# A change to a kernel

A Trainium2 kernel in raw Bass. Each change is traced through the code before it is run; then its result is given, and at the end why.

## The inputs

From the reference program:

~~~python
kernel_name = 'mk_adj_resnorm_d2_adj_r2_9432c3'
~~~

The reference program's inputs, by name, type and shape:

~~~text
x: float32 [5120, 64]
adj: float32 [5120, 5120]
L0_gnn_W_u: float32 [64, 64]
L0_gnn_diag_u: float32 [2048]
L0_gnn_par_u: float32 [2]
L0_gnn_W_i: float32 [64, 64]
L0_gnn_diag_i: float32 [3072]
L0_gnn_par_i: float32 [2]
L0_gnn_ln_gamma: float32 [64]
L0_gnn_ln_beta: float32 [64]
L1_gnn_W: float32 [64, 64]
L1_gnn_b: float32 [64]
~~~

## The kernel

This version passes the check below.

~~~python
import concourse.bass as bass
from concourse import mybir
from contextlib import ExitStack
N = 5120
F = 64
P = 128
NB = N // P
JW = 512
JB = JW // P
NJ = N // JW
CB = 4
NQ = NB // CB
GB = 8
NG = NB // GB
RES = 2
USERS = 2048 // P
HS = NG * JB
T_STEPS = 16
TURN_T = 17
EPS = 1e-5
NORMS = [("h", 0)] + [v for g in range(1, NG) for v in (("h", g), ("y", g - 1))] + [("y", NG - 1)]
ROOT_AFTER = [9, 12, 14, 16, 18, 19]
WARM = 4
MAIN_STEPS = 8
def build(nc, x, adj, W_u, diag_u, par_u, W_i, diag_i, par_i, gamma, beta, W1, b1, out):
    f32 = mybir.dt.float32
    bf16 = mybir.dt.bfloat16
    ALU = mybir.AluOpType
    ACT = mybir.ActivationFunctionType
    AX = mybir.AxisListType.X
    x_rows = x.rearrange("(b p) f -> p b f", p=P)
    out_rows = out.rearrange("(b p) f -> p b f", p=P)
    adj_rows = adj.rearrange("(b p) j -> p b j", p=P)
    ctx = ExitStack()
    with ctx:
        def sb(name, shape, dt=f32):
            return ctx.enter_context(nc.sbuf_tensor(name, shape, dt))
        def sem(name):
            return ctx.enter_context(nc.semaphore(name))
        tile = [[sb(f"adj_{s}_{q}", [P, CB, JW]) for q in range(NQ)] for s in range(RES)]
        WB = CB // RES
        wide = [tile[m % RES][m // RES][:, :, :].rearrange("p b j -> p (b j)").rearrange("p (b j) -> p b j", b=WB)
                for m in range(RES * NQ)]
        X = sb("X", [P, NB, F])
        E = sb("E", [P, NB, F])
        T = [sb(f"T{i}", [P, JB, F + 1]) for i in range(2)]
        adjT = [[sb(f"adjT{h}_{i}", [P, JW]) for i in range(2)] for h in range(2)]
        turn = [sb(f"turn{i}", [P, JW]) for i in range(2)]
        xT = adjT[0][1]
        Y = [sb(f"Y{i}", [P, GB, F]) for i in range(2)]
        C = sb("C", [P, GB, F])
        SQ = sb("SQ", [P, GB, F])
        ident = sb("ident", [P, P])
        fold = sb("fold", [P, F])
        fold_t = sb("fold_t", [P, F + 1])
        zeros = sb("zeros", [P, 512], bf16)
        Wd = sb("Wd", [P, 3, 2 * F])
        gamma_b = sb("gamma_b", [P, F])
        beta_b = sb("beta_b", [P, F])
        bias_b = sb("bias_b", [P, F])
        par = sb("par", [P, 4])
        par2 = sb("par2", [P, 2])
        diag = sb("diag", [NB, P])
        scale = sb("scale", [P, NB])
        deg = sb("deg", [P, NB])
        dinv = sb("dinv", [P, NB])
        mask = sb("mask", [P, NB])
        rsum = sb("rsum", [P, GB])
        var = sb("var", [P, GB])
        std = sb("std", [P, GB])
        rstd = sb("rstd", [P, GB])
        h_rstd = [sb(f"h_rstd{i}", [P, GB]) for i in range(2)]
        bank = [ctx.enter_context(nc.psum_tensor(f"bank{i}", [P, 512], f32)) for i in range(8)]
        half = [slice(0, F), slice(F, 2 * F)]
        t_acc = bank[5]
        t_turn = bank[5][:, 0:JB * (F + 1)].rearrange("p (b f) -> p b f", f=F + 1)
        h_turn = bank[5][:, :].rearrange("p (b f) -> p b f", f=F)
        o_turn = [bank[4 + i][:, 0:JB * F].rearrange("p (b f) -> p b f", f=F) for i in range(2)]
        tr = [bank[6], bank[7]]
        xT_ps = bank[6]
        xw_ps = bank[7][:, :].rearrange("p (b f) -> p b f", f=F)
        x_loaded = [sem(f"x_loaded{g}") for g in range(NG)]
        consts_loaded = sem("consts_loaded")
        weights_loaded = sem("weights_loaded")
        adj_loaded = [[sem(f"adj_loaded_{s}_{q}") for q in range(NQ)] for s in range(RES)]
        chunk_used = sem("chunk_used")
        chunk_swept = sem("chunk_swept")
        out_stored = [sem(f"out_stored{i}") for i in range(2)]
        pool_chain = sem("pool_chain")
        weights_zeroed = sem("weights_zeroed")
        ident_ready = sem("ident_ready")
        fold_ready = sem("fold_ready")
        zeros_ready = sem("zeros_ready")
        ones_ready = sem("ones_ready")
        diagT_done = sem("diagT_done")
        xT_done = sem("xT_done")
        xT_ready = sem("xT_ready")
        xw_done = sem("xw_done")
        e_ready = sem("e_ready")
        z_ready = sem("z_ready")
        residual_ready = sem("residual_ready")
        t_done = sem("t_done")
        tT_ready = sem("tT_ready")
        t_turned = sem("t_turned")
        t_ready = sem("t_ready")
        tr_done = [sem(f"tr_done{i}") for i in range(2)]
        adjT_ready = [sem(f"adjT_ready{i}") for i in range(2)]
        h_done = sem("h_done")
        hT_ready = sem("hT_ready")
        h_turned = sem("h_turned")
        h_read = sem("h_read")
        h_squared = sem("h_squared")
        h_rstd_ready = sem("h_rstd_ready")
        var_ready = sem("var_ready")
        root_ready = sem("root_ready")
        normed = sem("normed")
        x1_ready = sem("x1_ready")
        dinv_sum = sem("dinv_sum")
        dinv_root = sem("dinv_root")
        acc_done = sem("acc_done")
        oT_ready = sem("oT_ready")
        o_turned = sem("o_turned")
        o_read = sem("o_read")
        o_centred = sem("o_centred")
        o_squared = sem("o_squared")
        o_var = sem("o_var")
        o_root = sem("o_root")
        out_ready = sem("out_ready")
        dve_chain = sem("dve_chain")
        finish_chain = sem("finish_chain")
        def feat(v, n=GB):
            return v[:, :].unsqueeze(1).to_broadcast([P, n, F])
        def rows(v, n=GB, f=F):
            return v.unsqueeze(2).to_broadcast([P, n, f])
        block = ctx.enter_context(nc.Block())
        @block.sync
        def _(sp):
            def load(s, q, J):
                sp.dma_start(tile[s][q][:, :, :], adj_rows[:, q * CB:(q + 1) * CB, bass.ds(J * JW, JW)])\
                  .then_inc(adj_loaded[s][q], 16)
            for p in range(RES):
                for q in range(NQ):
                    load(p, q, RES + p)
                    if p == 0 and q == 0:
                        sp.wait_ge(weights_loaded, 16 * 6)
                        sp.wait_ge(consts_loaded, 16 * 7)
            with sp.Fori(0, (NJ - 2 * RES) // RES) as it:
                for s in range(RES):
                    for q in range(NQ):
                        sp.wait_ge(chunk_used, (it * RES + s) * NQ + q + 1)
                        load(s, q, it * RES + (2 * RES + s))
            for s in range(RES):
                for q in range(NQ):
                    sp.wait_ge(chunk_used, (NJ - 2 * RES + s) * NQ + q + 1)
                    load(s, q, s)
            for k in range(1, NJ // RES):
                for m in range(RES * NQ):
                    if k == 1 and m >= RES * (NQ - 1):
                        sp.wait_ge(acc_done, m - RES * (NQ - 1) + 1)
                    elif k == 1:
                        sp.wait_ge(chunk_swept, m + 1)
                    else:
                        sp.wait_ge(chunk_swept, RES * (NQ - 1) + (k - 2) * RES * NQ + m + 1)
                    sp.dma_start(wide[m], adj_rows[:, m * WB:(m + 1) * WB, k * RES * JW:(k + 1) * RES * JW])\
                      .then_inc(adj_loaded[m % RES][m // RES], 16)
        @block.gpsimd
        def _(pool):
            chain = [0]
            def link(ins):
                chain[0] += 1
                ins.then_inc(pool_chain, 1)
                pool.wait_ge(pool_chain, chain[0])
            def put(v, value, pattern, base):
                return nc.gpsimd.affine_select(out=v, in_=v, compare_op=ALU.not_equal, fill=value,
                                               base=base, pattern=pattern, channel_multiplier=1)
            nc.gpsimd.memset(Wd[:, :, :], 0.0).then_inc(weights_zeroed, 1)
            link(nc.gpsimd.memset(ident[:, :], 0.0))
            put(ident[:, :], 1.0, [[-1, P]], 0).then_inc(ident_ready, 1)
            nc.gpsimd.memset(E[:, :, F - 1:F], 1.0).then_inc(ones_ready, 1)
            nc.gpsimd.memset(zeros[:, :], 0.0).then_inc(zeros_ready, 1)
            link(nc.gpsimd.memset(fold[:, :], 0.0))
            link(put(fold[:, :], 1.0, [[-1, F]], 0))
            put(fold[:, :], 1.0, [[-1, F]], -F).then_inc(fold_ready, 1)
            link(nc.gpsimd.memset(fold_t[:, :], 0.0))
            link(nc.gpsimd.memset(fold_t[:, F - 1:F], -1.0))
            for h in range(2):
                link(put(fold_t[:, 0:F - 1], 1.0, [[-1, F - 1]], -h * F))
                link(put(fold_t[:, F - 1:F], 0.0, [[0, 1]], -(h * F + F - 1)))
                put(fold_t[:, F:F + 1], 1.0, [[0, 1]], -(h * F + F - 1)).then_inc(fold_ready, 1)
                pool.wait_ge(fold_ready, 2 + h)
            pool.wait_ge(consts_loaded, 16 * 7)
            for g in range(NG):
                pool.wait_ge(e_ready, g + 1)
                Xg = X[:, g * GB:(g + 1) * GB, :]
                link(nc.gpsimd.tensor_scalar(Xg, Xg, 2.0, None, ALU.mult))
                nc.gpsimd.tensor_tensor(Xg, Xg, feat(beta_b), ALU.add).then_inc(residual_ready, 1)
            def norm_h(g):
                Yg = Y[g % 2][:, :, :]
                pool.wait_ge(h_read, g + 1)
                nc.gpsimd.tensor_tensor(SQ[:, :, :], Yg, Yg, ALU.mult).then_inc(h_squared, 1)
                pool.wait_ge(h_rstd_ready, g + 1)
                link(nc.gpsimd.tensor_tensor(Yg, Yg, rows(h_rstd[g % 2][:, :]), ALU.mult))
                link(nc.gpsimd.tensor_tensor(Yg, Yg, feat(gamma_b), ALU.mult))
                if g == 0:
                    pool.wait_ge(residual_ready, NG)
                nc.gpsimd.tensor_tensor(Yg, Yg, X[:, g * GB:(g + 1) * GB, :], ALU.add).then_inc(normed, 1)
            for g in range(NG):
                norm_h(g)
        @block.scalar
        def _(act):
            for g in range(NG):
                act.dma_start(X[:, g * GB:(g + 1) * GB, :], x_rows[:, g * GB:(g + 1) * GB, :])\
                   .then_inc(x_loaded[g], 16)
                if g == 0:
                    act.dma_start(diag[0:USERS, :], diag_u.rearrange("(b p) -> b p", p=P)).then_inc(consts_loaded, 16)
                    act.dma_start(diag[USERS:NB, :], diag_i.rearrange("(b p) -> b p", p=P)).then_inc(consts_loaded, 16)
                    act.dma_start(par[:, 0:2], par_u.unsqueeze(0).to_broadcast([P, 2])).then_inc(consts_loaded, 16)
                    act.dma_start(par[:, 2:4], par_i.unsqueeze(0).to_broadcast([P, 2])).then_inc(consts_loaded, 16)
                    act.wait_ge(weights_zeroed, 1)
                    for i, w in enumerate((W_u, W_i, W1)):
                        for r in range(2):
                            act.dma_start(Wd[r * F:(r + 1) * F, i, r * F:(r + 1) * F], w)\
                               .then_inc(weights_loaded, 16)
            for v, d in ((gamma_b, gamma), (beta_b, beta), (bias_b, b1)):
                act.dma_start(v[:, :], d.unsqueeze(0).to_broadcast([P, F])).then_inc(consts_loaded, 16)
            def copy_xT(n):
                act.wait_ge(xT_done, n + 1)
                nc.scalar.activation(xT[:, :], xT_ps[:, :], ACT.Copy).then_inc(xT_ready, 1)
            def copy_adjT(h, step, n):
                act.wait_ge(tr_done[h], step * HS + (n + 1))
                nc.scalar.activation(adjT[h][n % 2][:, :], tr[h][:, :], ACT.Copy).then_inc(adjT_ready[h], 1)
            for g in range(NG):
                copy_xT(g)
            with act.Fori(0, MAIN_STEPS) as step:
                for n in range(HS):
                    copy_adjT(0, step, n)
            for n in range(HS):
                copy_adjT(0, MAIN_STEPS, n)
            act.wait_ge(dinv_sum, 1)
            nc.scalar.activation(dinv[:, :], dinv[:, :], ACT.Sqrt).then_inc(dinv_root, 1)
            def root(n):
                act.wait_ge(var_ready, n + 1)
                nc.scalar.activation(std[:, :], var[:, :], ACT.Sqrt).then_inc(root_ready, 1)
            def copy_hT(g):
                act.wait_ge(h_done, g + 1)
                if g >= 2:
                    act.wait_ge(h_turned, g - 1)
                nc.scalar.activation(turn[g % 2][:, :], bank[g][:, :], ACT.Copy).then_inc(hT_ready, 1)
            for n in range(HS):
                for h in range(2):
                    copy_adjT(h, NJ - 1, n)
                if n % JB == 1 and n >= JB:
                    copy_hT(n // JB - 1)
                if n in ROOT_AFTER:
                    root(ROOT_AFTER.index(n))
            copy_hT(NG - 1)
            for g, n in enumerate(range(len(ROOT_AFTER), len(NORMS))):
                root(n)
                if g < 3:
                    copy_xT(NG + g)
            copy_xT(NG + 3)
            copy_xT(NG + 4)
            def copy_oT(J):
                if J < RES:
                    act.wait_ge(acc_done, J + 1)
                    act.wait_ge(h_turned, NG)
                else:
                    act.wait_ge(chunk_swept, RES * (NQ - 1) + J // RES * RES * NQ)
                    act.wait_ge(o_turned, J - RES + 1)
                nc.scalar.activation(turn[J % RES][:, :], bank[J % 4][:, :], ACT.Copy).then_inc(oT_ready, 1)
            def finish(J):
                par_ = J % RES
                act.wait_ge(o_centred, J + 1)
                nc.scalar.activation(Y[0][:, JB:2 * JB, :], Y[0][:, 0:JB, :], ACT.Square).then_inc(o_squared, 1)
                act.wait_ge(o_var, J + 1)
                nc.scalar.activation(std[:, 0:JB], var[:, 0:JB], ACT.Sqrt).then_inc(o_root, 1)
                act.wait_ge(out_ready, J + 1)
                act.dma_start(out_rows[:, J * JB:(J + 1) * JB, :], Y[1][:, par_ * JB:(par_ + 1) * JB, :])\
                   .then_inc(out_stored[par_], 16)
            for k in range(NJ // RES):
                for s in range(RES):
                    copy_oT(k * RES + s)
                for s in range(RES):
                    finish(k * RES + s)
            for i in range(2):
                act.wait_ge(out_stored[i], 16 * (NJ // 2))
        @block.vector
        def _(dve):
            chain = [0]
            def link(ins):
                chain[0] += 1
                ins.then_inc(dve_chain, 1)
                dve.wait_ge(dve_chain, chain[0])
            v = nc.vector
            dve.wait_ge(consts_loaded, 16 * 7)
            link(v.tensor_tensor(par2[:, 0:1], par[:, 0:1], par[:, 1:2], ALU.mult))
            link(v.tensor_tensor(par2[:, 1:2], par[:, 2:3], par[:, 3:4], ALU.mult))
            dve.wait_ge(diagT_done, 1)
            link(v.tensor_scalar(scale[:, 0:USERS], bank[5][:, 0:USERS], par2[:, 0:1], None, ALU.mult))
            link(v.tensor_scalar(scale[:, USERS:NB], bank[5][:, USERS:NB], par2[:, 1:2], None, ALU.mult))
            for g in range(NG):
                b0, b1_ = g * GB, (g + 1) * GB
                dve.wait_ge(xw_done, g + 1)
                link(v.tensor_tensor(C[:, :, :], xw_ps, rows(scale[:, b0:b1_]), ALU.mult))
                link(v.tensor_tensor(C[:, :, :], C[:, :, :], X[:, b0:b1_, :], ALU.add))
                link(v.tensor_reduce(rsum[:, :], C[:, :, :], AX, ALU.add))
                v.scalar_tensor_tensor(E[:, b0:b1_, 0:F - 1], rows(rsum[:, :], GB, F - 1), -1.0 / F,
                                       C[:, :, 0:F - 1], ALU.mult, ALU.add).then_inc(e_ready, 1)
            def copy_tT(step):
                dve.wait_ge(t_done, step + 1)
                v.tensor_copy(turn[0][:, :], t_acc[:, :]).then_inc(tT_ready, 1)
            def copy_t(step, i):
                dve.wait_ge(t_turned, step + 1)
                v.tensor_copy(T[i][:, :, :], t_turn).then_inc(t_ready, 1)
                v.tensor_copy(deg[:, bass.ds(step * JB, JB)], t_turn[:, :, F]).then_inc(t_ready, 1)
            def copy_adjT(step, n):
                dve.wait_ge(tr_done[1], step * HS + (n + 1))
                v.tensor_copy(adjT[1][n % 2][:, :], tr[1][:, :]).then_inc(adjT_ready[1], 1)
            def second_halves(step, i):
                for n in range(HS):
                    copy_adjT(step, n)
                    if n == T_STEPS - 1:
                        copy_tT(step + 1)
                    if n == TURN_T:
                        copy_t(step + 1, 1 - i)
            copy_tT(0)
            copy_t(0, 0)
            with dve.Fori(0, MAIN_STEPS // 2) as it:
                for i in range(2):
                    second_halves(it * 2 + i, i)
            second_halves(MAIN_STEPS, 0)
            dve.wait_ge(t_ready, 2 * NJ)
            late = RES * JB
            link(v.tensor_scalar(mask[:, late:NB], deg[:, 0:NB - late], 1.0, None, ALU.add))
            link(v.tensor_scalar(mask[:, 0:late], deg[:, NB - late:NB], 1.0, None, ALU.add))
            v.tensor_scalar(dinv[:, :], mask[:, :], 1.2e-38, None, ALU.max).then_inc(dinv_sum, 1)
            dve.wait_ge(dinv_root, 1)
            link(v.tensor_scalar(mask[:, :], mask[:, :], 0.0, None, ALU.is_gt))
            link(v.reciprocal(dinv[:, :], dinv[:, :]))
            link(v.tensor_tensor(dinv[:, :], dinv[:, :], mask[:, :], ALU.mult))
            def inverse_std(n, dst):
                v.tensor_scalar(var[:, :], rsum[:, :], 1.0 / F, EPS, ALU.mult, ALU.add).then_inc(var_ready, 1)
                dve.wait_ge(root_ready, n + 1)
                return v.reciprocal(dst, std[:, :])
            def stats_h(g, n):
                dve.wait_ge(h_turned, g + 1)
                v.tensor_copy(Y[g % 2][:, :, :], h_turn).then_inc(h_read, 1)
                if g == NG - 1:
                    make_z(0)
                dve.wait_ge(h_squared, g + 1)
                link(v.tensor_reduce(rsum[:, :], SQ[:, :, :], AX, ALU.add))
                inverse_std(n, h_rstd[g % 2][:, :]).then_inc(h_rstd_ready, 1)
            def norm_y(g, n):
                dve.wait_ge(normed, g + 1)
                Yg = Y[g % 2][:, :, :]
                link(v.tensor_reduce(rsum[:, :], Yg, AX, ALU.add))
                link(v.scalar_tensor_tensor(C[:, :, :], rows(rsum[:, :]), -1.0 / F, Yg, ALU.mult, ALU.add))
                link(v.tensor_tensor(Yg, C[:, :, :], C[:, :, :], ALU.mult))
                link(v.tensor_reduce(rsum[:, :], Yg, AX, ALU.add))
                link(inverse_std(n, rstd[:, :]))
                v.tensor_tensor(X[:, g * GB:(g + 1) * GB, :], C[:, :, :], rows(rstd[:, :]), ALU.mult)\
                 .then_inc(x1_ready, 1)
            def make_z(g):
                dve.wait_ge(xw_done, NG + g + 1)
                v.tensor_tensor(E[:, g * GB:(g + 1) * GB, :], xw_ps, rows(dinv[:, g * GB:(g + 1) * GB]),
                                ALU.mult).then_inc(z_ready, 1)
            for n, (what, g) in enumerate(NORMS):
                if what == "h":
                    stats_h(g, n)
                else:
                    norm_y(g, n)
                if (what, g) == ("y", NG - 2):
                    make_z(1)
            for g in range(2, NG):
                make_z(g)
            def finish(J):
                i = J % RES
                o, sq, r = Y[0][:, 0:JB, :], Y[0][:, JB:2 * JB, :], rstd[:, 0:JB]
                stage = Y[1][:, i * JB:(i + 1) * JB, :]
                blocks = slice(J * JB, (J + 1) * JB)
                def after(n, ins):
                    ins.then_inc(finish_chain, 1)
                    dve.wait_ge(finish_chain, J * 6 + n)
                dve.wait_ge(o_turned, J + 1)
                if J >= 1:
                    dve.wait_ge(out_ready, J)
                v.tensor_tensor(o, o_turn[i], E[:, blocks, :], ALU.add).then_inc(o_read, 1)
                dve.wait_ge(o_read, J + 1)
                after(1, v.tensor_tensor(o, o, rows(dinv[:, blocks], JB), ALU.mult))
                after(2, v.tensor_tensor(o, o, feat(bias_b, JB), ALU.add))
                after(3, v.scalar_tensor_tensor(o, o, 0.0, X[:, blocks, :], ALU.max, ALU.add))
                after(4, v.tensor_reduce(rsum[:, 0:JB], o, AX, ALU.add))
                v.scalar_tensor_tensor(o, rows(rsum[:, 0:JB], JB), -1.0 / F, o, ALU.mult, ALU.add)\
                 .then_inc(o_centred, 1)
                dve.wait_ge(o_squared, J + 1)
                after(5, v.tensor_reduce(rsum[:, 0:JB], sq, AX, ALU.add))
                v.tensor_scalar(var[:, 0:JB], rsum[:, 0:JB], 1.0 / F, EPS, ALU.mult, ALU.add).then_inc(o_var, 1)
                dve.wait_ge(o_root, J + 1)
                after(6, v.reciprocal(r, std[:, 0:JB]))
                if J >= RES:
                    dve.wait_ge(out_stored[i], J // RES * 16)
                v.tensor_tensor(stage, o, rows(r, JB), ALU.mult).then_inc(out_ready, 1)
            for J in range(NJ):
                finish(J)
        @block.tensor
        def _(pe):
            mm = nc.tensor.matmul
            pe.wait_ge(ident_ready, 1)
            pe.wait_ge(consts_loaded, 16 * 7)
            nc.tensor.transpose(bank[5][:, 0:NB], diag[:, :], ident[0:NB, 0:NB]).then_inc(diagT_done, 1)
            pe.wait_ge(weights_loaded, 16 * 6)
            def transpose_rows(g):
                for i in range(GB // 2):
                    b = g * GB + 2 * i
                    last = nc.tensor.transpose(xT_ps[:, i * P:(i + 1) * P],
                                               X[:, b:b + 2, :].rearrange("p b f -> p (b f)"), ident[:, :])
                last.then_inc(xT_done, 1)
            def project(n, w):
                pe.wait_ge(xT_ready, n + 1)
                for i in range(GB // 2):
                    last = mm(bank[7][:, i * P:(i + 1) * P], xT[:, i * P:(i + 1) * P], Wd[:, w, :],
                              start=True, stop=True)
                last.then_inc(xw_done, 1)
            def sweep(acc, s, b):
                return mm(acc[half[b % 2], :], E[:, b, :], tile[s][b // CB][:, b % CB, :],
                          start=(b < 2), stop=(b >= NB - 2))
            def project_x(g):
                pe.wait_ge(x_loaded[g], 16)
                if g >= 1:
                    pe.wait_ge(xT_ready, g)
                transpose_rows(g)
                if g >= 1:
                    pe.wait_ge(e_ready, g)
                project(g, 0 if g * GB < USERS else 1)
            project_x(0)
            project_x(1)
            pe.wait_ge(zeros_ready, 1)
            for _ in range(WARM):
                for g in range(NG):
                    mm(bank[g][:, :], zeros[:, 0:P], zeros[:, :], start=True, stop=True)
            for g in range(NG):
                if g + 1 < NG and g > 0:
                    project_x(g + 1)
                if g == 0:
                    pe.wait_ge(ones_ready, 1)
                pe.wait_ge(e_ready, g + 1)
                for b in range(g * GB, (g + 1) * GB):
                    if b % CB == 0:
                        pe.wait_ge(adj_loaded[0][b // CB], 16)
                    last = sweep(t_acc, 0, b)
            last.then_inc(t_done, 1)
            pe.wait_ge(fold_ready, 3)
            def turn_t(step):
                pe.wait_ge(tT_ready, step + 1)
                for jb in range(JB):
                    last = mm(t_turn[:, jb, :], turn[0][:, jb * P:(jb + 1) * P], fold_t[:, :], start=True, stop=True)
                last.then_inc(t_turned, 1)
            turn_t(0)
            def transpose_adj(s, n):
                gp, jb = n // JB, n % JB
                for h in range(2):
                    for k in range(CB):
                        last = nc.tensor.transpose(tr[h][:, k * P:(k + 1) * P],
                                                   tile[s][2 * gp + h][:, k, jb * P:(jb + 1) * P], ident[:, :])
                    last.then_inc(tr_done[h], 1)
            def turn_h(g):
                pe.wait_ge(hT_ready, g + 1)
                if g >= 1:
                    pe.wait_ge(h_read, g)
                for k in range(CB):
                    last = nc.tensor.transpose(bank[5][:, :].rearrange("p (h k f) -> p k h f", h=2, f=F)[:, k],
                                               turn[g % 2][:, k * P:(k + 1) * P], ident[:, :])
                last.then_inc(h_turned, 1)
            def h_step(step, s, loads=None):
                pe.wait_ge(t_ready, step * 2 + 2)
                for n in range(HS):
                    gp, jb = n // JB, n % JB
                    if loads is not None and n < T_STEPS:
                        for b in range(n * HS // T_STEPS * 2, (n + 1) * HS // T_STEPS * 2):
                            if b % CB == 0:
                                pe.wait_ge(adj_loaded[1 - s][b // CB], loads * 16)
                            last = sweep(t_acc, 1 - s, b)
                        if n == T_STEPS - 1:
                            last.then_inc(t_done, 1)
                    if loads is not None and n == TURN_T:
                        turn_t(step + 1)
                    if loads is None and n % JB == 2 and n >= JB:
                        turn_h(n // JB - 1)
                    for h in range(2):
                        pe.wait_ge(adjT_ready[h], step * HS + (n + 1))
                    if n + 1 < HS:
                        transpose_adj(s, n + 1)
                    elif loads is not None:
                        transpose_adj(1 - s, 0)
                    for h in range(2):
                        last = mm(bank[gp][half[h], :], T[s][:, jb, 0:F], adjT[h][n % 2][:, :],
                                  start=False, stop=False, skip_group_check=True)
                        if loads is not None and jb == JB - 1:
                            last.then_inc(chunk_used, 1)
                    if loads is None and jb == JB - 1:
                        last.then_inc(h_done, 1)
            pe.wait_ge(xT_ready, NG)
            transpose_adj(0, 0)
            with pe.Fori(0, MAIN_STEPS // 2) as it:
                h_step(it * 2, 0, it + 1)
                h_step(it * 2 + 1, 1, it + 2)
            h_step(MAIN_STEPS, 0, NJ // RES)
            h_step(NJ - 1, 1)
            def transpose_x1(g):
                pe.wait_ge(x1_ready, g + 1)
                pe.wait_ge(xT_ready, NG + g)
                transpose_rows(g)
            def project_x1(g):
                if g >= 1:
                    pe.wait_ge(z_ready, g)
                project(NG + g, 2)
            def out_sweep(J, q):
                for b in range(q * CB, (q + 1) * CB):
                    last = sweep(bank[J % 4], J % RES, b)
                last.then_inc(chunk_swept if q < NQ - 1 else acc_done, 1)
            def turn_o(J):
                pe.wait_ge(oT_ready, J + 1)
                if J == 0:
                    pe.wait_ge(h_read, NG)
                if J >= RES:
                    pe.wait_ge(o_read, J - RES + 1)
                for jb in range(JB):
                    last = mm(o_turn[J % RES][:, jb, :], turn[J % RES][:, jb * P:(jb + 1) * P], fold[:, :],
                              start=True, stop=True)
                last.then_inc(o_turned, 1)
            def first_round(lo, hi):
                for q in range(lo, hi):
                    pe.wait_ge(z_ready, q * CB // GB + 1)
                    for s in range(RES):
                        out_sweep(s, q)
            transpose_x1(0)
            turn_h(NG - 1)
            project_x1(0)
            transpose_x1(1)
            project_x1(1)
            transpose_x1(2)
            first_round(0, 2)
            project_x1(2)
            transpose_x1(3)
            first_round(2, 4)
            project_x1(3)
            first_round(4, 7)
            transpose_x1(4)
            first_round(7, 8)
            project_x1(4)
            first_round(8, NQ)
            def wide_sweep(k, m):
                for s in range(RES):
                    for b in range(m * WB, (m + 1) * WB):
                        last = mm(bank[(k * RES + s) % 4][half[b % 2], :], E[:, b, :],
                                  wide[m][:, b % WB, s * JW:(s + 1) * JW], start=(b < 2), stop=(b >= NB - 2))
                last.then_inc(chunk_swept, 1)
            for k in range(1, NJ // RES):
                if k >= 2:
                    pe.wait_ge(oT_ready, (k - 1) * RES)
                for m in range(RES * NQ):
                    pe.wait_ge(adj_loaded[m % RES][m // RES], (k + NJ // RES) * 16)
                    wide_sweep(k, m)
                    if m == 1:
                        for s in range(RES):
                            turn_o((k - 1) * RES + s)
            for s in range(RES):
                turn_o(NJ - RES + s)
_INS = ['x', 'adj', 'L0_gnn_W_u', 'L0_gnn_diag_u', 'L0_gnn_par_u', 'L0_gnn_W_i', 'L0_gnn_diag_i',
        'L0_gnn_par_i', 'L0_gnn_ln_gamma', 'L0_gnn_ln_beta', 'L1_gnn_W', 'L1_gnn_b']
def kernel(**inputs):
    import numpy as _np
    import concourse.bacc as _bacc
    from concourse import mybir as _mybir
    from concourse.bass_utils import run_bass_kernel_spmd as _run
    nc = _bacc.Bacc("TRN2", target_bir_lowering=False, num_devices=1)
    arrays, args = {}, []
    for name in _INS:
        a = _np.ascontiguousarray(inputs[name])
        arrays[f"in_{name}_dram"] = a
        args.append(nc.dram_tensor(f"in_{name}_dram", a.shape, _mybir.dt.from_np(a.dtype), kind="ExternalInput").ap())
    args.append(nc.dram_tensor("out_dram", (N, F), _mybir.dt.float32, kind="ExternalOutput").ap())
    build(nc, *args)
    r = _run(nc, [arrays], core_ids=[0])
    return r.results[0]["out_dram"]
~~~

## The check

Each version is built for the chip and then run in the instruction-level simulator with its race detector on. The run must end, and the outputs must be finite and agree with the reference within bounds. A version can fail by a data race, a semaphore race, a deadlock, NaN or inf, wrong values, a read of memory that it has not written, or a refusal by the build. The simulator fills memory that was never written with NaN and refuses most reads of bytes that still belong to an earlier tile. The race detector takes semaphore waits and drains, with what follows from them, as order. Queue order serves between TensorE's matmuls and transposes, except in the row-tile case below; on another engine it does not order a compute instruction's write after an earlier compute instruction's read, whatever the distance. It also counts as data races, when nothing orders them, two engines on one PSUM bank and 32-partition quadrant, reads included; two matmuls from different row tiles of one tiling mode into one bank and quadrant; and two Pool instructions in which different Q7 cores both read or both write the same 16 partitions, the cores being counted from each operand's start partition. A wait on an engine's compute instruction covers its earlier compute instructions. Most reads of SBUF or PSUM bytes last written under another tensor's name are refused, padding included.

## Change 1, to the kernel above

~~~diff
--- before.py
+++ after.py
@@ -15,13 +15,18 @@
 RES = 2
 USERS = 2048 // P
 HS = NG * JB
-T_STEPS = 16
-TURN_T = 17
+Q32 = 32
+NS = 13
+NU = NG * (NJ - 1)
+SPARE = NB // CB * RES - NS
+T_UNITS = 4
+ACT_MOVES = [(1, 0), (2, 1), (3, 2), (0, 3), (2, 0), (1, 3), (3, 1)]
+DVE_MOVES = [(0, 0), (1, 1), (2, 2), (3, 3)]
+DMA_MOVES = [(0, 1), (1, 2), (2, 3), (3, 0), (0, 2)]
 EPS = 1e-5
 NORMS = [("h", 0)] + [v for g in range(1, NG) for v in (("h", g), ("y", g - 1))] + [("y", NG - 1)]
 ROOT_AFTER = [9, 12, 14, 16, 18, 19]
 WARM = 4
-MAIN_STEPS = 8
 def build(nc, x, adj, W_u, diag_u, par_u, W_i, diag_i, par_i, gamma, beta, W1, b1, out):
     f32 = mybir.dt.float32
     bf16 = mybir.dt.bfloat16
@@ -37,16 +42,20 @@
             return ctx.enter_context(nc.sbuf_tensor(name, shape, dt))
         def sem(name):
             return ctx.enter_context(nc.semaphore(name))
-        tile = [[sb(f"adj_{s}_{q}", [P, CB, JW]) for q in range(NQ)] for s in range(RES)]
+        slot = [sb(f"slot{i}", [P, CB, JW]) for i in range(NS)]
+        cut = [sb(f"cut{i}", [P, 4, 2, JW]) for i in range(2)]
+        turned = [sb(f"turned{i}", [P, 4, 2, JW]) for i in range(2)]
         WB = CB // RES
-        wide = [tile[m % RES][m // RES][:, :, :].rearrange("p b j -> p (b j)").rearrange("p (b j) -> p b j", b=WB)
-                for m in range(RES * NQ)]
         X = sb("X", [P, NB, F])
         E = sb("E", [P, NB, F])
         T = [sb(f"T{i}", [P, JB, F + 1]) for i in range(2)]
-        adjT = [[sb(f"adjT{h}_{i}", [P, JW]) for i in range(2)] for h in range(2)]
+        spare_of = [v[:, :, :, :].rearrange("p c h j -> p (c h j)") for v in (*cut, *turned)]
+        spare = [spare_of[i // 2][:, i % 2 * CB * JW:(i % 2 + 1) * CB * JW].rearrange("p (b j) -> p b j", b=CB)
+                 for i in range(SPARE)]
+        adjT = [spare_of[3][:, (2 + i) * 2 * JW:(3 + i) * 2 * JW].rearrange("p (e j) -> p e j", e=2)
+                for i in range(2)]
         turn = [sb(f"turn{i}", [P, JW]) for i in range(2)]
-        xT = adjT[0][1]
+        xT = turn[1][:, :]
         Y = [sb(f"Y{i}", [P, GB, F]) for i in range(2)]
         C = sb("C", [P, GB, F])
         SQ = sb("SQ", [P, GB, F])
@@ -82,8 +91,14 @@
         x_loaded = [sem(f"x_loaded{g}") for g in range(NG)]
         consts_loaded = sem("consts_loaded")
         weights_loaded = sem("weights_loaded")
-        adj_loaded = [[sem(f"adj_loaded_{s}_{q}") for q in range(NQ)] for s in range(RES)]
-        chunk_used = sem("chunk_used")
+        slot_loaded = [sem(f"slot_loaded{i}") for i in range(NS)]
+        spare_loaded = [sem(f"spare_loaded{i}") for i in range(SPARE)]
+        chunk_summed = sem("chunk_summed")
+        chunk_cut = sem("chunk_cut")
+        moved_act = sem("moved_act")
+        moved_dve = sem("moved_dve")
+        moved_dma = [sem(f"moved_dma{i}") for i in range(2)]
+        turned_used = sem("turned_used")
         chunk_swept = sem("chunk_swept")
         out_stored = [sem(f"out_stored{i}") for i in range(2)]
         pool_chain = sem("pool_chain")
@@ -103,7 +118,7 @@
         tT_ready = sem("tT_ready")
         t_turned = sem("t_turned")
         t_ready = sem("t_ready")
-        tr_done = [sem(f"tr_done{i}") for i in range(2)]
+        tr_done = sem("tr_done")
         adjT_ready = [sem(f"adjT_ready{i}") for i in range(2)]
         h_done = sem("h_done")
         hT_ready = sem("hT_ready")
@@ -132,37 +147,48 @@
             return v[:, :].unsqueeze(1).to_broadcast([P, n, F])
         def rows(v, n=GB, f=F):
             return v.unsqueeze(2).to_broadcast([P, n, f])
+        def chunk(step, q):
+            return slot[(step * NQ + q) % NS]
+        def loads_before(i):
+            return len(range(i, NJ * NQ, NS))
+        def resident(s, q):
+            if s == 0 and q < SPARE:
+                return spare[q], spare_loaded[q], 1
+            i = ((NJ - RES + s) * NQ + q) % NS
+            return slot[i][:, :, :], slot_loaded[i], loads_before(i)
+        pair = [resident(m % RES, m // RES)[0].rearrange("p b j -> p (b j)").rearrange("p (b j) -> p b j", b=WB)
+                for m in range(RES * NQ)]
         block = ctx.enter_context(nc.Block())
         @block.sync
         def _(sp):
-            def load(s, q, J):
-                sp.dma_start(tile[s][q][:, :, :], adj_rows[:, q * CB:(q + 1) * CB, bass.ds(J * JW, JW)])\
-                  .then_inc(adj_loaded[s][q], 16)
-            for p in range(RES):
-                for q in range(NQ):
-                    load(p, q, RES + p)
-                    if p == 0 and q == 0:
-                        sp.wait_ge(weights_loaded, 16 * 6)
-                        sp.wait_ge(consts_loaded, 16 * 7)
-            with sp.Fori(0, (NJ - 2 * RES) // RES) as it:
-                for s in range(RES):
-                    for q in range(NQ):
-                        sp.wait_ge(chunk_used, (it * RES + s) * NQ + q + 1)
-                        load(s, q, it * RES + (2 * RES + s))
-            for s in range(RES):
-                for q in range(NQ):
-                    sp.wait_ge(chunk_used, (NJ - 2 * RES + s) * NQ + q + 1)
-                    load(s, q, s)
+            def load(view, landed, q, J):
+                sp.dma_start(view, adj_rows[:, q * CB:(q + 1) * CB, J * JW:(J + 1) * JW]).then_inc(landed, 16)
+            for c in range(NJ * NQ):
+                if c >= NS:
+                    n = c - NS
+                    if n % NQ == NQ - 1:
+                        sp.wait_ge(t_done, n // NQ + 1)
+                    else:
+                        sp.wait_ge(chunk_summed, n // NQ * (NQ - 1) + n % NQ + 1)
+                    sp.wait_ge(chunk_cut, c - NS + 1)
+                load(slot[c % NS][:, :, :], slot_loaded[c % NS], c % NQ, (c // NQ + RES) % NJ)
+                if c == 0:
+                    sp.wait_ge(weights_loaded, 16 * 6)
+                    sp.wait_ge(consts_loaded, 16 * 7)
+            sp.wait_ge(turned_used, NU)
+            for q in range(SPARE):
+                load(spare[q], spare_loaded[q], q, 0)
             for k in range(1, NJ // RES):
                 for m in range(RES * NQ):
-                    if k == 1 and m >= RES * (NQ - 1):
-                        sp.wait_ge(acc_done, m - RES * (NQ - 1) + 1)
+                    s, q = m % RES, m // RES
+                    if k == 1 and q == NQ - 1:
+                        sp.wait_ge(acc_done, s + 1)
                     elif k == 1:
                         sp.wait_ge(chunk_swept, m + 1)
                     else:
                         sp.wait_ge(chunk_swept, RES * (NQ - 1) + (k - 2) * RES * NQ + m + 1)
-                    sp.dma_start(wide[m], adj_rows[:, m * WB:(m + 1) * WB, k * RES * JW:(k + 1) * RES * JW])\
-                      .then_inc(adj_loaded[m % RES][m // RES], 16)
+                    sp.dma_start(pair[m], adj_rows[:, m * WB:(m + 1) * WB, k * RES * JW:(k + 1) * RES * JW])\
+                      .then_inc(resident(s, q)[1], 16)
         @block.gpsimd
         def _(pool):
             chain = [0]
@@ -225,17 +251,22 @@
                 act.dma_start(v[:, :], d.unsqueeze(0).to_broadcast([P, F])).then_inc(consts_loaded, 16)
             def copy_xT(n):
                 act.wait_ge(xT_done, n + 1)
-                nc.scalar.activation(xT[:, :], xT_ps[:, :], ACT.Copy).then_inc(xT_ready, 1)
-            def copy_adjT(h, step, n):
-                act.wait_ge(tr_done[h], step * HS + (n + 1))
-                nc.scalar.activation(adjT[h][n % 2][:, :], tr[h][:, :], ACT.Copy).then_inc(adjT_ready[h], 1)
+                nc.scalar.activation(xT, xT_ps[:, :], ACT.Copy).then_inc(xT_ready, 1)
+            def copy_adjT(e, n):
+                act.wait_ge(tr_done, n + 1)
+                nc.scalar.activation(adjT[n % 2][:, e, :], tr[e][:, :], ACT.Copy).then_inc(adjT_ready[e], 1)
             for g in range(NG):
                 copy_xT(g)
-            with act.Fori(0, MAIN_STEPS) as step:
-                for n in range(HS):
-                    copy_adjT(0, step, n)
-            for n in range(HS):
-                copy_adjT(0, MAIN_STEPS, n)
+            for u in range(NU):
+                act.wait_ge(chunk_cut, 2 * u + 2)
+                if u >= 2:
+                    act.wait_ge(turned_used, u - 1)
+                for a, c in DMA_MOVES:
+                    act.dma_start(turned[u % 2][c * Q32:(c + 1) * Q32, a, :, :], cut[u % 2][a * Q32:(a + 1) * Q32, c, :, :])\
+                       .then_inc(moved_dma[u % 2], 16)
+                for a, c in ACT_MOVES:
+                    nc.scalar.activation(turned[u % 2][c * Q32:(c + 1) * Q32, a, :, :],
+                                         cut[u % 2][a * Q32:(a + 1) * Q32, c, :, :], ACT.Copy).then_inc(moved_act, 1)
             act.wait_ge(dinv_sum, 1)
             nc.scalar.activation(dinv[:, :], dinv[:, :], ACT.Sqrt).then_inc(dinv_root, 1)
             def root(n):
@@ -247,8 +278,8 @@
                     act.wait_ge(h_turned, g - 1)
                 nc.scalar.activation(turn[g % 2][:, :], bank[g][:, :], ACT.Copy).then_inc(hT_ready, 1)
             for n in range(HS):
-                for h in range(2):
-                    copy_adjT(h, NJ - 1, n)
+                for e in range(2):
+                    copy_adjT(e, n)
                 if n % JB == 1 and n >= JB:
                     copy_hT(n // JB - 1)
                 if n in ROOT_AFTER:
@@ -312,23 +343,42 @@
             def copy_t(step, i):
                 dve.wait_ge(t_turned, step + 1)
                 v.tensor_copy(T[i][:, :, :], t_turn).then_inc(t_ready, 1)
-                v.tensor_copy(deg[:, bass.ds(step * JB, JB)], t_turn[:, :, F]).then_inc(t_ready, 1)
-            def copy_adjT(step, n):
-                dve.wait_ge(tr_done[1], step * HS + (n + 1))
-                v.tensor_copy(adjT[1][n % 2][:, :], tr[1][:, :]).then_inc(adjT_ready[1], 1)
-            def second_halves(step, i):
-                for n in range(HS):
-                    copy_adjT(step, n)
-                    if n == T_STEPS - 1:
-                        copy_tT(step + 1)
-                    if n == TURN_T:
-                        copy_t(step + 1, 1 - i)
+                v.tensor_copy(deg[:, step * JB:(step + 1) * JB], t_turn[:, :, F]).then_inc(t_ready, 1)
+            def cut_chunk(c):
+                u, h = c // 2, c % 2
+                dve.wait_ge(slot_loaded[c % NS], (c // NS + 1) * 16)
+                if u >= 2 and h == 0:
+                    dve.wait_ge(moved_act, (u - 1) * len(ACT_MOVES))
+                    dve.wait_ge(moved_dma[u % 2], u // 2 * len(DMA_MOVES) * 16)
+                    dve.wait_ge(moved_dve, (u - 1) * len(DVE_MOVES))
+                v.transpose(cut[u % 2][:, :, h, :].rearrange("p c (j k r) -> p j k c r", j=JB, r=Q32),
+                            slot[c % NS][:, :, :].rearrange("p k (j c r) -> p j k c r", j=JB, r=Q32))\
+                 .then_inc(chunk_cut, 1)
+            def move(u):
+                dve.wait_ge(chunk_cut, 2 * u + 2)
+                if u >= 2:
+                    dve.wait_ge(turned_used, u - 1)
+                for a, c in DVE_MOVES:
+                    v.tensor_copy(turned[u % 2][c * Q32:(c + 1) * Q32, a, :, :],
+                                  cut[u % 2][a * Q32:(a + 1) * Q32, c, :, :]).then_inc(moved_dve, 1)
+            for c in range(4):
+                cut_chunk(c)
+            move(0)
             copy_tT(0)
             copy_t(0, 0)
-            with dve.Fori(0, MAIN_STEPS // 2) as it:
-                for i in range(2):
-                    second_halves(it * 2 + i, i)
-            second_halves(MAIN_STEPS, 0)
+            for u in range(NU):
+                turn_due = u % NG == T_UNITS
+                step = u // NG + 1
+                if turn_due:
+                    copy_tT(step)
+                if u + 2 < NU:
+                    cut_chunk(2 * u + 4)
+                if turn_due:
+                    copy_t(step, step % 2)
+                if u + 2 < NU:
+                    cut_chunk(2 * u + 5)
+                if u + 1 < NU:
+                    move(u + 1)
             dve.wait_ge(t_ready, 2 * NJ)
             late = RES * JB
             link(v.tensor_scalar(mask[:, late:NB], deg[:, 0:NB - late], 1.0, None, ALU.add))
@@ -421,9 +471,8 @@
                     last = mm(bank[7][:, i * P:(i + 1) * P], xT[:, i * P:(i + 1) * P], Wd[:, w, :],
                               start=True, stop=True)
                 last.then_inc(xw_done, 1)
-            def sweep(acc, s, b):
-                return mm(acc[half[b % 2], :], E[:, b, :], tile[s][b // CB][:, b % CB, :],
-                          start=(b < 2), stop=(b >= NB - 2))
+            def sweep(acc, view, b):
+                return mm(acc[half[b % 2], :], E[:, b, :], view[:, b % CB, :], start=(b < 2), stop=(b >= NB - 2))
             def project_x(g):
                 pe.wait_ge(x_loaded[g], 16)
                 if g >= 1:
@@ -444,11 +493,11 @@
                 if g == 0:
                     pe.wait_ge(ones_ready, 1)
                 pe.wait_ge(e_ready, g + 1)
-                for b in range(g * GB, (g + 1) * GB):
-                    if b % CB == 0:
-                        pe.wait_ge(adj_loaded[0][b // CB], 16)
-                    last = sweep(t_acc, 0, b)
-            last.then_inc(t_done, 1)
+                for q in range(g * GB // CB, (g + 1) * GB // CB):
+                    pe.wait_ge(slot_loaded[q], 16)
+                    for b in range(q * CB, (q + 1) * CB):
+                        last = sweep(t_acc, slot[q], b)
+                    last.then_inc(chunk_summed if q < NQ - 1 else t_done, 1)
             pe.wait_ge(fold_ready, 3)
             def turn_t(step):
                 pe.wait_ge(tT_ready, step + 1)
@@ -456,56 +505,77 @@
                     last = mm(t_turn[:, jb, :], turn[0][:, jb * P:(jb + 1) * P], fold_t[:, :], start=True, stop=True)
                 last.then_inc(t_turned, 1)
             turn_t(0)
-            def transpose_adj(s, n):
+            def transpose_adj(n):
                 gp, jb = n // JB, n % JB
-                for h in range(2):
-                    for k in range(CB):
-                        last = nc.tensor.transpose(tr[h][:, k * P:(k + 1) * P],
-                                                   tile[s][2 * gp + h][:, k, jb * P:(jb + 1) * P], ident[:, :])
-                    last.then_inc(tr_done[h], 1)
+                for m in range(2 * CB):
+                    for e in range(2):
+                        last = nc.tensor.transpose(tr[e][:, :].rearrange("p (h a k r) -> p h k a r", h=2, k=CB, r=Q32)
+                                                   [:, m // CB, m % CB],
+                                                   chunk(NJ - 1, 2 * gp + m // CB)[half[e], m % CB, jb * P:(jb + 1) * P],
+                                                   ident[half[e], half[e]])
+                last.then_inc(tr_done, 1)
             def turn_h(g):
                 pe.wait_ge(hT_ready, g + 1)
                 if g >= 1:
                     pe.wait_ge(h_read, g)
                 for k in range(CB):
                     last = nc.tensor.transpose(bank[5][:, :].rearrange("p (h k f) -> p k h f", h=2, f=F)[:, k],
-                                               turn[g % 2][:, k * P:(k + 1) * P], ident[:, :])
+                                               turn[g % 2][:, :].rearrange("p (a k r) -> p k a r", k=CB, r=Q32)[:, k],
+                                               ident[:, :])
                 last.then_inc(h_turned, 1)
-            def h_step(step, s, loads=None):
+            def h_step(step):
+                pe.wait_ge(t_ready, step * 2 + 2)
+                for gp in range(NG):
+                    u = step * NG + gp
+                    if gp < T_UNITS:
+                        first, last_pair = gp * HS // T_UNITS, (gp + 1) * HS // T_UNITS
+                    else:
+                        first = last_pair = 0
+                    for jb in range(JB):
+                        for p in range(first + jb * (last_pair - first) // JB, first + (jb + 1) * (last_pair - first) // JB):
+                            q = p // 2
+                            if p % 2 == 0:
+                                c = (step + 1) * NQ + q
+                                pe.wait_ge(slot_loaded[c % NS], (c // NS + 1) * 16)
+                            for b in (2 * p, 2 * p + 1):
+                                last = sweep(t_acc, chunk(step + 1, q), b)
+                            if p == HS - 1:
+                                last.then_inc(t_done, 1)
+                            elif p % 2 == 1:
+                                last.then_inc(chunk_summed, 1)
+                        if gp == T_UNITS and jb == 1:
+                            turn_t(step + 1)
+                        if jb == 0:
+                            pe.wait_ge(moved_act, (u + 1) * len(ACT_MOVES))
+                            pe.wait_ge(moved_dve, (u + 1) * len(DVE_MOVES))
+                            pe.wait_ge(moved_dma[u % 2], (u // 2 + 1) * len(DMA_MOVES) * 16)
+                        for h in range(2):
+                            last = mm(bank[gp][half[h], :], T[step % 2][:, jb, 0:F],
+                                      turned[u % 2][:, :, h, jb * P:(jb + 1) * P],
+                                      start=False, stop=False, skip_group_check=True)
+                    last.then_inc(turned_used, 1)
+            def last_h_step():
+                step = NJ - 1
+                transpose_adj(0)
                 pe.wait_ge(t_ready, step * 2 + 2)
                 for n in range(HS):
                     gp, jb = n // JB, n % JB
-                    if loads is not None and n < T_STEPS:
-                        for b in range(n * HS // T_STEPS * 2, (n + 1) * HS // T_STEPS * 2):
-                            if b % CB == 0:
-                                pe.wait_ge(adj_loaded[1 - s][b // CB], loads * 16)
-                            last = sweep(t_acc, 1 - s, b)
-                        if n == T_STEPS - 1:
-                            last.then_inc(t_done, 1)
-                    if loads is not None and n == TURN_T:
-                        turn_t(step + 1)
-                    if loads is None and n % JB == 2 and n >= JB:
-                        turn_h(n // JB - 1)
+                    if n % JB == 2 and n >= JB:
+                        turn_h(gp - 1)
+                    for e in range(2):
+                        pe.wait_ge(adjT_ready[e], n + 1)
+                    if n + 1 < HS:
+                        transpose_adj(n + 1)
                     for h in range(2):
-                        pe.wait_ge(adjT_ready[h], step * HS + (n + 1))
-                    if n + 1 < HS:
-                        transpose_adj(s, n + 1)
-                    elif loads is not None:
-                        transpose_adj(1 - s, 0)
-                    for h in range(2):
-                        last = mm(bank[gp][half[h], :], T[s][:, jb, 0:F], adjT[h][n % 2][:, :],
+                        last = mm(bank[gp][half[h], :], T[step % 2][:, jb, 0:F],
+                                  adjT[n % 2][:, :, h * JW // 2:(h + 1) * JW // 2],
                                   start=False, stop=False, skip_group_check=True)
-                        if loads is not None and jb == JB - 1:
-                            last.then_inc(chunk_used, 1)
-                    if loads is None and jb == JB - 1:
+                    if jb == JB - 1:
                         last.then_inc(h_done, 1)
             pe.wait_ge(xT_ready, NG)
-            transpose_adj(0, 0)
-            with pe.Fori(0, MAIN_STEPS // 2) as it:
-                h_step(it * 2, 0, it + 1)
-                h_step(it * 2 + 1, 1, it + 2)
-            h_step(MAIN_STEPS, 0, NJ // RES)
-            h_step(NJ - 1, 1)
+            for step in range(NJ - 1):
+                h_step(step)
+            last_h_step()
             def transpose_x1(g):
                 pe.wait_ge(x1_ready, g + 1)
                 pe.wait_ge(xT_ready, NG + g)
@@ -514,10 +584,20 @@
                 if g >= 1:
                     pe.wait_ge(z_ready, g)
                 project(NG + g, 2)
-            def out_sweep(J, q):
+            def out_sweep(s, q):
+                view, landed, loads = resident(s, q)
+                pe.wait_ge(landed, loads * 16)
                 for b in range(q * CB, (q + 1) * CB):
-                    last = sweep(bank[J % 4], J % RES, b)
+                    last = sweep(bank[s], view, b)
                 last.then_inc(chunk_swept if q < NQ - 1 else acc_done, 1)
+            def pair_sweep(k, m):
+                landed, loads = resident(m % RES, m // RES)[1:]
+                pe.wait_ge(landed, (loads + k) * 16)
+                for s in range(RES):
+                    for b in range(m * WB, (m + 1) * WB):
+                        last = mm(bank[(k * RES + s) % 4][half[b % 2], :], E[:, b, :],
+                                  pair[m][:, b % WB, s * JW:(s + 1) * JW], start=(b < 2), stop=(b >= NB - 2))
+                last.then_inc(chunk_swept, 1)
             def turn_o(J):
                 pe.wait_ge(oT_ready, J + 1)
                 if J == 0:
@@ -549,18 +629,11 @@
             first_round(7, 8)
             project_x1(4)
             first_round(8, NQ)
-            def wide_sweep(k, m):
-                for s in range(RES):
-                    for b in range(m * WB, (m + 1) * WB):
-                        last = mm(bank[(k * RES + s) % 4][half[b % 2], :], E[:, b, :],
-                                  wide[m][:, b % WB, s * JW:(s + 1) * JW], start=(b < 2), stop=(b >= NB - 2))
-                last.then_inc(chunk_swept, 1)
             for k in range(1, NJ // RES):
                 if k >= 2:
                     pe.wait_ge(oT_ready, (k - 1) * RES)
                 for m in range(RES * NQ):
-                    pe.wait_ge(adj_loaded[m % RES][m // RES], (k + NJ // RES) * 16)
-                    wide_sweep(k, m)
+                    pair_sweep(k, m)
                     if m == 1:
                         for s in range(RES):
                             turn_o((k - 1) * RES + s)
~~~

### Trace

1. Hunks in order.
 - Constants: NS=13, NU=45, SPARE=20-13=7, T_UNITS=4, three move lists; MAIN_STEPS goes.
 - SBUF: 13 `slot`, 2 `cut`, 2 `turned` replace 20 tiles and 4 `adjT`; `spare` and `adjT` become views of cut/turned; `xT` becomes `turn[1]`.
 - Semaphores: slot_loaded, spare_loaded, chunk_summed, chunk_cut, moved_act, moved_dve, moved_dma[2], turned_used; a single `tr_done`.
 - `chunk`, `resident`, `pair` helpers.
 - SP: an unrolled ring of 100 loads, 7 spare loads, then pair loads.
 - ACT: 5 DMAs and 7 copies per unit; both copies in the last step.
 - DVE: 32x32 transposes into `cut`, 4 copies per unit.
 - PE: sweeps from slots, matmuls from `turned`, split transposes in the last step (banks 6, 7), a permuted `turn_h`, `out_sweep`, `pair_sweep`.

2. Space. Old: 20*8192 + 4*2048 = 172032 bytes. New: 13*8192 = 106496, plus 4*16384 = 65536, again 172032. The rest: X, E 20480; T 2080; turn 4096; Y 4096; C, SQ 4096; ident 512; fold 256; fold_t 260; zeros 1024; Wd 1536; gamma/beta/bias 768; par 24; diag 512; four [P,40] 640; small ones 192. Sum 212604 against about 208 KiB. The total equals the old one, and padding of the few odd sizes is also unchanged, so it fits.

3. Views. `spare[0..5]` fill cut0, cut1, turned0. `spare[6]` is elements 0:2048 of turned1. `adjT[i]` is 2048+1024i of turned1. Disjoint, and all bytes keep their tensor's name.

4. Do the transposed bytes mean the right thing? `v.transpose` streams blocks (j,k,c) of 32. Input strides are j 128, k 512, c 32; output strides j 128, k 32, c 1024. So cut[32a+r, c, h, (j k i)] = slot[32a+i, k, 128j+32c+r]. Moves send block (a,c) to turned partitions 32c.., index a. For `jb`, partition 32c+r is the column within the block, and the moving order is (a,k,i), 4*128 = 512. In `turn_h`, `"p (a k r) -> p k a r"[:, k]` selects (a,r), the row's partition. Consistent.
 The move lists have 7+4+5 = 16 pairs; diagonal on DVE, the twelve others once each. Complete.

5. Is the transpose operand legal? It has four free dims after the partition. The Trainium skill gives a 4-D tensor layout and 32x32 block transposes to SBUF. Input c,r merge and output j,k merge, so three dims would suffice. Whether the builder accepts this shape for fp32 is not printed; a residual risk. The matmul's moving [P,4,128] against a [64,512] output has equal counts. Partition dims are plain slices at 0/32/64/96.

6. Ring loads. c=13: n=0, waits chunk_summed 1 and chunk_cut 1. c=22: n=9, waits t_done 1. c=99: n=86, chunk_summed 8*9+7=79, chunk_cut 87. PE increments chunk_summed 9 times a step (odd p below 19) and t_done once at p=19. Step 0 does the same by `q < NQ - 1`. Chunks cut number 4+2*43 = 90 = 2*NU, so 87 is reached. Each reload follows both readers' waits, so `slot_loaded` cannot be met by a later load.

7. Could the ring deadlock? At s, gp=3, PE sweeps chunk 10s+19, whose load needs chunk 10s+6 cut. DVE cuts that in trip 5s+1, which needs moved_act of unit 5s+1 and so turned_used 5s: PE finished unit 5s-1. PE is at 5s+3. No cycle. At gp=0 chunk 10s+12 needs 10s-1 cut, done earlier. At u=4 DVE takes `copy_tT(1)` after t_done 2 (PE unit 3, fed by move(3) in trip 2), then `copy_t` after t_turned 2, given at PE unit 4 jb=1, which needs move(4), done in trip 3. At u=44 the same with step 9, move(44) done in trip 43. It closes.

8. Reuse of cut and turned. Writing cut for u waits moved_act (u-1)*7, moved_dve (u-1)*4 and moved_dma[u%2] (u//2)*80: exactly units through u-2. u=2: 7, 4, 80. u=44: 301, 172, 22*80. Writing turned waits turned_used u-1, PE finished unit u-2. Both ACT and DVE wait it, and the DMAs issue after ACT's wait.
 Five DMAs share one semaphore. The Trainium skill's DMA page warns that a later DMA's increments can fill an earlier wait. Here the waited value is the full sum of all five, and the next unit of that parity is issued only after PE's turned_used, which follows PE's wait; DVE's wait precedes the cut that lets unit u's DMAs start. No foreign increment can arrive.

9. T and bank 5. `copy_t(step, step % 2)` overwrites T last read at step-2; t_turned follows those reads. `turn[0]` is rewritten after t_done, behind the previous turn_t. Sweeps into bank 5 start after `t_ready, step * 2 + 2`. Ordered.

10. Last step. `transpose_adj(0)` writes banks 6 and 7; PE has waited xT_ready 5 and e_ready 5. It reads chunks 90 and 91, whose loads h_step(8) waited. Row tile 0 (e=0) writes only bank 6, row tile 64 only bank 7, so the row-tile bank rule is not touched. `tr_done` rides only the last, e=1. Does it cover e=0? The Trainium skill's TensorE page states matmuls complete in program order across tiles, and the check lets a wait cover earlier instructions. Closed.
 tr[e] columns are (h,a',k,r); adjT[:, :, 256h:256h+256] gives (e,a',k,r) = (a,k,r), matching step 4. Next transposes wait both adjT_ready. ACT's copy n overwrites adjT[n%2] after tr_done n+1, which follows matmul n-2. The first write into turned1's second half follows tr_done 1, behind unit 43's reads.

11. `xT` in `turn[1]`. Early: copy_xT(n+1) waits a transpose queued behind project(n). copy_hT(1) waits h_done 2, behind all projections. copy_xT(5) waits xT_done 6, and transpose_x1(0) follows turn_h(3) on PE. copy_oT(1) waits acc_done 2, behind project(9). Each wait closes a reader.

12. Residents. Chunks 87..89 sit in slots 9,10,11; 90..99 in 12,0..8. Thirteen distinct, column blocks (8+2)%10=0 and 1. loads_before: 8 for slots 0..8, 7 for 9..12. Spares load after turned_used 45; PE then has waited every move, so cut's readers are done too. Pair load k=1 waits chunk_swept m+1, matching the order q then s; m=18,19 wait acc_done 1,2. PE waits (loads+k)*16: one load per k. Correct.

13. Neighbours. The removed DVE `copy_adjT` loops take their tr_done waits with them; ACT has both copies. ACT waits dinv_sum, which DVE gives after t_ready 20, before the last-step copies; DVE's dinv_root wait has no circle. Semaphores grow by a few.

14. Weighing: no race, count or layout fault was found. The riskiest new access is the write of `cut`/`turned` under shared DMA semaphores, closed by `dve.wait_ge(moved_dma[u % 2], u // 2 * len(DMA_MOVES) * 16)` and `turned_used`. What remains is builder acceptance of the multi-dim transpose and the 3-D stationary operand in `turn_h`. Forecast: it passes.

Verdict before the run: it passes the check (chance of passing: 80 in 100).

### Result

The version was refused by the build.

~~~text
AssertionError: matmul: the stationary operand (lhsT) lowers to [[512, 128], [128, 4], [1, 32]], which must be a [K, M] pattern with exactly one free dimension (got 3 dims including the partition dim); slice or rearrange lhsT so its free dims merge (the compiler back end: "RHS AP can only have one free dimension")
  line 455, in build: @block.tensor
  line 578, in _: last_h_step()
  line 564, in last_h_step: turn_h(gp - 1)
  line 522, in turn_h: last = nc.tensor.transpose(bank[5][:, :].rearrange("p (h k f) -> p k h f", h=2, f=F)[:, k],
~~~

## Trying a fix

The build wants one free dimension in a stationary operand. In `turn_h` the change feeds `turn[g % 2]` through `"p (a k r) -> p k a r"` at index k. That leaves a with step CB * Q32 = 128 and count 4, and r with step 1 and count 32: the message's [128, 4] and [1, 32], behind 128 partitions of step 512. The a step is not 32, so the two dims cannot merge. Step 14 only left this operand as a risk. The order itself is needed, since `bank[g]` now holds its columns as (a, k, r). A repair can place each block's 128 columns together before the transpose. `copy_hT` already copies the whole bank, so it can store (k, a, r) at no extra instruction. The split transposes of `transpose_adj` keep one free dimension.

~~~diff
--- before.py
+++ after.py
@@ -277,5 +277,7 @@
                 if g >= 2:
                     act.wait_ge(h_turned, g - 1)
-                nc.scalar.activation(turn[g % 2][:, :], bank[g][:, :], ACT.Copy).then_inc(hT_ready, 1)
+                nc.scalar.activation(turn[g % 2][:, :].rearrange("p (k a r) -> p a k r", k=CB, r=Q32),
+                                     bank[g][:, :].rearrange("p (a k r) -> p a k r", k=CB, r=Q32),
+                                     ACT.Copy).then_inc(hT_ready, 1)
             for n in range(HS):
                 for e in range(2):
@@ -521,5 +523,5 @@
                 for k in range(CB):
                     last = nc.tensor.transpose(bank[5][:, :].rearrange("p (h k f) -> p k h f", h=2, f=F)[:, k],
-                                               turn[g % 2][:, :].rearrange("p (a k r) -> p k a r", k=CB, r=Q32)[:, k],
+                                               turn[g % 2][:, k * P:(k + 1) * P],
                                                ident[:, :])
                 last.then_inc(h_turned, 1)
~~~

Column 128a + 32k + r of the bank lands at 128k + 32a + r of `turn`, so each block is one contiguous run of 128 and its transpose puts row 32a + r on that partition. Both copy operands are [128, 4, 4, 32]; bytes, semaphores and waits stay. The trace had passed the earlier matmuls and the vector block before stopping. What remains is a hidden fault, chiefly in the strided 32x32 vector transpose or the 64-row transposes. A pass is likely. Chance of passing: 77 in 100.

The patched version passed the check.

The run confirms that the build accepts the operand and that the outputs agree, though the patched version was not run on a chip. The patch cures the fault: it adds no wait or instruction and gives up no part of the change. Another place to mend would be the order of the moving columns in both kinds of h matmul, so that `bank[g]` already holds (k, a, r); no run tested that.

## Why change 1 failed

The deciding rule comes from the build's message: the free dimensions of a stationary operand must merge into one. For two dimensions of more than one element each, that needs the outer step to equal the inner step times the inner count. Before the change, `turn[g % 2][:, k * P:(k + 1) * P]` met the rule as one run, because the bank's columns already stood block by block.

On a chip. The build refuses this version, so no program exists and nothing reaches a chip.

The trace in hindsight. Step 5 went wrong. It checked the DVE transpose and "The matmul's moving [P,4,128]", but not the stationary operand of any changed TensorE instruction. Step 4 had already looked at the `turn_h` view and stopped at "Consistent", which settles which elements are read, not whether the operand is legal. Step 14 then named that operand as a leftover doubt and forecast a pass without working it out, although `k=CB` and `r=Q32` give the strides.

The other stationary operands, such as `T[step % 2][:, jb, 0:F]` and `chunk(NJ - 1, 2 * gp + m // CB)[half[e], m % CB, jb * P:(jb + 1) * P]`, each keep one free dimension.

The doubt about the DVE transpose proved empty: the patched version keeps that instruction and passed. The space total, 212604 bytes, and the ring counts stand.

To carry over. When a change permutes what a TensorE transpose or matmul reads, write out the step and count of each free dimension of the stationary operand and check that they merge into one. A legal moving or output pattern with several dimensions says nothing about it.
